# A change to a kernel

A Trainium2 kernel in raw Bass for eight cores. Each change is traced through the code before it is run; then its result is given, and at the end why.

## The inputs

From the reference program:

~~~python
kernel_name = 'mk_seq_preln_d1_jaxref_1024_75665b'
def setup_inputs(seed: int = 0):
    np.random.seed(seed)
    _w = jnp.asarray
    def _L0_attn_setup():
        import jax, jax.numpy as jnp
        import numpy as np
        HEADS = 16
        NUM_CHUNKS = 8
        key = jax.random.key(seed)
        ks = jax.random.split(key, 6)
        B, T, C = (4, 4096, 1024)
        s = 1.0 / np.sqrt(C)
        x = jax.random.normal(ks[0], (B, T, C), jnp.float32)
        Wqkv = jax.random.normal(ks[1], (3 * C, C), jnp.float32) * s
        Wout = jax.random.normal(ks[2], (C, C), jnp.float32) * s
        bout = jnp.zeros((C,), jnp.float32)
        Wl1 = jax.random.normal(ks[3], (64, 1), jnp.float32)
        bl1 = jnp.zeros((64,), jnp.float32)
        Wl2 = jax.random.normal(ks[4], (HEADS, 64), jnp.float32) * 0.125
        bl2 = jnp.zeros((HEADS,), jnp.float32)
        return dict(x=x, Wqkv=Wqkv, Wout=Wout, bout=bout, Wl1=Wl1, bl1=bl1, Wl2=Wl2, bl2=bl2)
    _L0_attn_in = _L0_attn_setup()
    def _L0_ffn_setup():
        import jax, jax.numpy as jnp
        import numpy as np
        HIDDEN_SIZE = 1024
        NUM_EXPERTS = 8
        MOE_INTERMEDIATE_SIZE = 1408
        NUM_EXPERTS_PER_TOK = 2
        SHARED_EXPERT_INTERMEDIATE_SIZE = 2816
        B, T = (2, 1024)
        W_SCALE = 0.02
        key = jax.random.key(seed)
        ks = jax.random.split(key, 8)
        H, E, I, SI = (HIDDEN_SIZE, NUM_EXPERTS, MOE_INTERMEDIATE_SIZE, SHARED_EXPERT_INTERMEDIATE_SIZE)
        return {'x': jax.random.normal(ks[0], (B, T, H), jnp.float32), 'gate_w': jax.random.normal(ks[1], (E, H), jnp.float32) * W_SCALE, 'experts_gate_up': jax.random.normal(ks[2], (E, 2 * I, H), jnp.float32) * W_SCALE, 'experts_down': jax.random.normal(ks[3], (E, H, I), jnp.float32) * W_SCALE, 'shared_gate_w': jax.random.normal(ks[4], (SI, H), jnp.float32) * W_SCALE, 'shared_up_w': jax.random.normal(ks[5], (SI, H), jnp.float32) * W_SCALE, 'shared_down_w': jax.random.normal(ks[6], (H, SI), jnp.float32) * W_SCALE, 'shared_expert_gate_w': jax.random.normal(ks[7], (1, H), jnp.float32) * W_SCALE}
    _L0_ffn_in = _L0_ffn_setup()
    _d = {
        "L0_attn_x": _L0_attn_in["x"],
        "L0_attn_Wqkv": _L0_attn_in["Wqkv"],
        "L0_attn_Wout": _L0_attn_in["Wout"],
        "L0_attn_bout": _L0_attn_in["bout"],
        "L0_attn_Wl1": _L0_attn_in["Wl1"],
        "L0_attn_bl1": _L0_attn_in["bl1"],
        "L0_attn_Wl2": _L0_attn_in["Wl2"],
        "L0_attn_bl2": _L0_attn_in["bl2"],
        "L0_ffn_gate_w": _L0_ffn_in["gate_w"],
        "L0_ffn_experts_gate_up": _L0_ffn_in["experts_gate_up"],
        "L0_ffn_experts_down": _L0_ffn_in["experts_down"],
        "L0_ffn_shared_gate_w": _L0_ffn_in["shared_gate_w"],
        "L0_ffn_shared_up_w": _L0_ffn_in["shared_up_w"],
        "L0_ffn_shared_down_w": _L0_ffn_in["shared_down_w"],
        "L0_ffn_shared_expert_gate_w": _L0_ffn_in["shared_expert_gate_w"],
    }
    _x0 = _d["L0_attn_x"]
    _d["L0_attn_x"] = jax.random.normal(jax.random.fold_in(jax.random.key(seed), 1), (8, 2048, 1024), dtype=_x0.dtype)
    del _x0
    return _d
~~~

## The kernel

This version passes the check below. Parts that the changes do not touch are left out, as marked.

~~~python
import contextlib
import numpy as np
import concourse.bass as bass
import concourse.mybir as mybir
from concourse.bass_utils import run_bass_kernel_spmd
F32 = mybir.dt.float32
BF16 = mybir.dt.bfloat16
I32 = mybir.dt.int32
U32 = mybir.dt.uint32
AF = mybir.ActivationFunctionType
ALU = mybir.AluOpType
AX = mybir.AxisListType
T = 2048
C = 1024
KC = 8
NT = 16
NP = 8
NG = 32
E = 8
I_MOE = 1408
NE = 9
NCORE = 8
NBLK = 39
SPL = 21
NPIECE = (8192, 14336, 11264)
P1 = NPIECE[0]
P2 = NPIECE[0] + NPIECE[1]
ROW = sum(NPIECE)
NW = 768
OOB = 4095
CORDER = (1, 6, 2, 5, 3, 4)
B_HI = 0
B_XL = 0
B_XN = 6144
B_WQK = 8192
B_V = 24576
B_LO = 33792
B_WOUT = B_LO
B_BOUT = B_LO + P1
B_XR = B_BOUT + 2048
B_EX = B_XR + 8192
B_XN2 = B_LO + P2
B_XT32 = B_XN2 + 4096
B_ATN = B_XT32 + 4096
B_ATT2 = B_ATN + 1024
B_XNT2 = 67584
B_WV = B_XNT2 + 8192
B_SCR = 83968
S_ATT = 0
S_XNT = 6144
S_QK = 14336
S_SQ = 17408
B_END = B_SCR + 19968
K_DE = 0
K_K128 = 8
K_BI = 23
K_LE = 62
K_ROWM = 126
K_GE = 127
K_G39 = 135
K_NT = 143
K_PT = 144
N_CST = 146
def build_nc():
    nc = bass.Bass("TRN2", target_bir_lowering=False)
    d_x = nc.dram_tensor("x", [T, C], F32, kind="ExternalInput")
    d_wqk = nc.dram_tensor("wqk", [128, 16384], F32, kind="ExternalInput")
    d_wv = nc.dram_tensor("wv", [128, 8192], F32, kind="ExternalInput")
    d_wout = nc.dram_tensor("wout", [128, 8192], F32, kind="ExternalInput")
    d_ffnw = [nc.dram_tensor(f"ffnw{q}", [NW, NPIECE[q]], F32, kind="ExternalInput")
              for q in range(3)]
    d_edw = nc.dram_tensor("edw", [256, ROW], F32, kind="ExternalInput")
    d_shw = nc.dram_tensor("shw", [256, ROW], F32, kind="ExternalInput")
    d_gw = nc.dram_tensor("gw", [128, KC * NE], F32, kind="ExternalInput")
    d_bout = nc.dram_tensor("boutp", [128, C], F32, kind="ExternalInput")
    d_idn = nc.dram_tensor("idn", [128, 128], F32, kind="ExternalInput")
    d_onesf = nc.dram_tensor("onesf", [128, 128], F32, kind="ExternalInput")
    d_ups = nc.dram_tensor("ups", [128, 128], F32, kind="ExternalInput")
    d_wl1t = nc.dram_tensor("wl1t", [1, 64], F32, kind="ExternalInput")
    d_bl1 = nc.dram_tensor("bl1c", [64, 1], F32, kind="ExternalInput")
    d_wl2t = nc.dram_tensor("wl2t", [65, 16], F32, kind="ExternalInput")
    d_cst = nc.dram_tensor("cst", [128, N_CST], F32, kind="ExternalInput")
    d_rows = nc.dram_tensor("rows0", [128, 16], I32, kind="ExternalInput")
    d_iota = nc.dram_tensor("iota0", [128, 128], F32, kind="ExternalInput")
    d_val = nc.dram_tensor("val0", [128, 192], F32, kind="ExternalInput")
    d_zero = nc.dram_tensor("zrows", [128, C], F32, kind="ExternalInput")
    d_out = nc.dram_tensor("out", [T + 128, C], F32, kind="ExternalOutput")
    d_wb = [nc.dram_tensor(f"wb{q}", [NW, NPIECE[q]], BF16) for q in range(2)] + [d_ffnw[2]]
    d_xn = nc.dram_tensor("xnd", [T + 128, C], BF16)
    BIG = nc.alloc_sbuf_tensor("big", [128, B_END], BF16)
    IDN32 = nc.alloc_sbuf_tensor("idn32", [128, 128], F32)
    ONESF = nc.alloc_sbuf_tensor("onesf_sb", [128, 128], BF16)
    IDB = nc.alloc_sbuf_tensor("idb", [128, 128], BF16)
    UPS = nc.alloc_sbuf_tensor("upss", [128, 128], BF16)
    GW = nc.alloc_sbuf_tensor("gwsb", [128, KC * NE], F32)
    LGA = nc.alloc_sbuf_tensor("lga", [128, NT * NE], F32)
    LCOL = nc.alloc_sbuf_tensor("lcols", [128, 256], F32)
    WL1T = nc.alloc_sbuf_tensor("wl1ts", [1, 64], F32)
    BL1 = nc.alloc_sbuf_tensor("bl1s", [64, 1], F32)
    WL2T = nc.alloc_sbuf_tensor("wl2ts", [65, 16], F32)
    ST1 = [nc.alloc_sbuf_tensor(f"sta{i}", [128, 18], F32) for i in range(2)]
    ST2 = [nc.alloc_sbuf_tensor(f"stb{i}", [128, 18], F32) for i in range(2)]
    MXB = [nc.alloc_sbuf_tensor(f"mxb{i}", [128, 4], F32) for i in range(2)]
    PRD = [nc.alloc_sbuf_tensor(f"prd{i}", [128, 2], F32) for i in range(2)]
    NEGB = [nc.alloc_sbuf_tensor(f"negb{i}", [128, 2], F32) for i in range(3)]
    RC = nc.alloc_sbuf_tensor("rcs", [128, 4], F32)
    PB = [nc.alloc_psum_tensor(f"pb{i}", [128, 512], F32) for i in range(8)]
    def bfv(off, n, p=128):
        return BIG[0:p, off:off + n]
    def f32v(off, nf, p=128):
        return BIG[0:p, off:off + 2 * nf].bitcast(F32)
    WQK = bfv(B_WQK, 16384)
    WV = bfv(B_WV, 8192)
    WOUT = bfv(B_WOUT, 8192)
    VB = [bfv(B_V + i * 4160, 4160) for i in range(2)]
    EXB = [bfv(B_EX + i * 1024, 1024) for i in range(4)]
    XL = [f32v(B_XL + i * 2048, 1024) for i in range(3)]
    XR = [f32v(B_XR + i * 2048, 1024) for i in range(4)]
    BOUT = f32v(B_BOUT, 1024)
    XN2 = [f32v(B_XN2 + i * 2048, 1024) for i in range(2)]
    XT32 = [f32v(B_XT32 + i * 2048, 1024) for i in range(2)]
    XN = [bfv(B_XN + i * 1024, 1024) for i in range(2)]
    ATN = [bfv(B_ATN + i * 512, 512) for i in range(2)]
    ATT = [bfv(B_SCR + S_ATT + i * 512, 512) for i in range(12)] + [
        bfv(B_ATT2 + i * 512, 512) for i in range(4)]
    XNT = [bfv(B_SCR + S_XNT + i * 4096, 4096) for i in range(2)]
    QR = [bfv(B_SCR + S_QK + i * 1024, 512) for i in range(3)]
    KR = [bfv(B_SCR + S_QK + i * 1024 + 512, 512) for i in range(3)]
    SQ = [bfv(B_SCR + S_SQ + i * 512, 512) for i in range(4)]
    XNT2 = [bfv(B_XNT2 + i * 4096, 4096) for i in range(4)]
    WS = bfv(0, B_XNT2)
    HI = B_HI
    LO = B_LO
    LOGP = f32v(B_XN2, 2048, 1)
    H1 = f32v(B_XN2 + 4096, 2048, 65)
    def sc(off, n, p=128):
        return BIG[0:p, B_SCR + off:B_SCR + off + n]
    def scf(off, nf, p=128):
        return BIG[0:p, B_SCR + off:B_SCR + off + 2 * nf].bitcast(F32)
    HR = [sc(i * 512, 512) for i in range(24)]
    SGB = [sc(12288, 512), sc(12800, 512)]
    XA = [f32v(B_XNT2 + i * 2048, 1024) for i in range(2)]
    f0 = 13312
    CST = scf(f0, N_CST)
    f0 += 2 * N_CST
    RT = []
# ... lines 147 to 150 left out
    TE = scf(f0, NBLK * 8)
# ... lines 152 to 162 left out
    EB = scf(f0, NBLK + 1)
    f0 += 80
    DE = scf(f0, NBLK + 1)
    f0 += 80
    WUP = sc(f0, 80).bitcast(U32)
    f0 += 80
    WDN = sc(f0, 80).bitcast(U32)
# ... lines 170 to 172 left out
    ROWSU = sc(f0, 32).bitcast(U32)
    ROWSI = sc(f0, 32).bitcast(I32)
    f0 += 32
    BLS = scf(f0, 32)
    f0 += 64
    SLS = scf(f0, 32)
# ... lines 179 to 181 left out
    VAL = sc(f0, 192)
    f0 += 192
    IOB = sc(f0, 128)
    f0 += 128
    IXU = sc(f0, 80).bitcast(U32)
    f0 += 80
    IXW = scf(f0, NBLK + 1)
    f0 += 80
    SELT = sc(f0, 128)
# ... lines 191 to 193 left out
    XG = [bfv(b1, 1024), bfv(b1 + 1024, 1024)] + [sc(i * 1024, 1024) for i in range(4)]
    XTB = [bfv(b1 + 2048, 1024), bfv(b1 + 3072, 1024)]
    HB = bfv(b2, I_MOE)
    HTB = bfv(b2 + 2048, I_MOE)
    YB = [f32v(b3, 1024), f32v(b3 + 2048, 1024), scf(4096, 1024), scf(6144, 1024)]
    OHS = [bfv(b1 + i * 1664, 512) for i in (0, 1)]
    OHB = [bfv(b1 + i * 1664 + 512, 4 * NBLK) for i in (0, 1)]
    TBR = [bfv(b1 + i * 1664 + 704, 24 * NBLK) for i in (0, 1)]
    def xa_of(t):
        return XA[t % 2] if t < 14 else YB[t - 14]
    def v3(ap, e=8):
        return ap.rearrange("p (t e) -> p t e", e=e)
    LG3 = v3(LGA[:], NE)
    KDE = CST[:, K_DE:K_DE + 8]
    K128 = CST[:, K_K128:K_K128 + 15]
    KBI = CST[:, K_BI:K_BI + NBLK]
    KLE = v3(CST[:, K_LE:K_LE + 64])
    KROWM = CST[:, K_ROWM:K_ROWM + 1]
    KGE = CST[:, K_GE:K_GE + 8]
    KG39 = CST[:, K_G39:K_G39 + 8]
    KNT = CST[:, K_NT:K_NT + 1]
    KPT = CST[:, K_PT:K_PT + 1]
    ORDER = [(0, 0), (0, 1), (0, 2)]
# ... lines 217 to 221 left out
    def slot(b):
        return ORDER[b][0]
    def nth(b):
        return ORDER[b][1]
    def blk(b):
        return nth(b) if slot(b) == 0 else NBLK - 1 - nth(b)
    def after(b):
        rest = [j for j in range(b + 1, NBLK) if slot(j) == slot(b)]
        return rest[0] if rest else None
    def may_need(b):
        j = blk(b)
        return range(1, min(j, 6) + 1) if slot(b) == 0 else range(max(1, j - 31), 7)
    def cols(c0, c1):
        n = -(-(c1 - c0) // 4096)
        w = (c1 - c0) // n
        return [(c0 + i * w, c0 + (i + 1) * w if i < n - 1 else c1) for i in range(n)]
    NPC = [len(cols(0, n)) for n in NPIECE]
    def xl_of(t):
        return XR[t] if t < 4 else XL[(t - 4) % 3]
    def i_c(tg, i):
        return tg * 22 + i
    def sh_base(i):
        return (HI, i) if i < 11 else (LO, i - 11)
    SLICES = [(k, q, c0, c1) for k in range(6) for q, c0, c1 in (
        (0, 0, 4096), (0, 4096, 8192), (1, 0, 3584), (1, 3584, 7168), (1, 7168, 10752),
        (1, 10752, 14336))]
    def gu_off(i, kc, up):
        q, r = i // 4, i % 4
        w = 512 if q < 2 else 384
        return q * 8192 + kc * 2 * w + up * w + r * 128
    def d_off(i):
        return NPIECE[0] + NPIECE[1] + i * 1024
# ... lines 254 to 263 left out
    def t_done(use):
        return ("xte", use[1] + 1) if use[0] == "x" else ("hte", use[1] * 3 + use[2] + 1)
    QC = ((0, 4), (4, 4), (8, 3))
    NSTEP = 36
    def at_step(t_):
        return 8 * (t_ // 4) - 8 + 2 * (t_ % 4) + (t_ < 8)
    SCHED = [("ls", 0), ("ls", 1), ("ln", 0), ("lx", 0), ("ls", 2), ("ln", 1), ("lx", 1),
# ... lines 271 to 321 left out
        SCHED.append(("step", g))
    for kind, lo, hi in (("lx", 0, NT), ("ln", 0, NT), ("ls", 0, NT)):
        assert [it[1] for it in SCHED if it[0] == kind] == list(range(lo, hi)), kind
    late = {}
    for i in range(8):
        late[i] = [("l2n", 11 + i), ("fx", 10 + i, 0), ("fx", 10 + i, 1), ("g", 9 + i)]
        late[i] = [it for it in late[i] if 0 <= it[1] < NT and it not in SCHED]
    for tg in range(4):
        for i in range(22):
            if tg == 0 and i < 4:
                SCHED += [("o", 12 + i, 0), ("o", 12 + i, 1), ("l2", 12 + i)]
            SCHED.append(("sc", tg, i))
            if i == 1 and tg:
                SCHED.append(("sd", tg - 1))
            if tg == 0:
                SCHED += late.get(i, [])
            for at, item in (((0, 8), "soft"), ((0, 12), "top2"), ((1, 4), "ranks"),
                             ((1, 6), "places"), ((1, 10), "steps")):
                if (tg, i) == at:
                    SCHED.append((item,))
# ... lines 342 to 351 left out
        (t_, hf) for t_ in range(NT) for hf in (0, 1)]
    a_uses, t7_uses = [], []
    for it in SCHED:
        k_ = it[0]
# ... lines 356 to 373 left out
    def o_bank(it):
        return PB[a_of[it] % 2] if it[1] < 12 else PB[4 + it[2]]
    def s_bank(u, hp):
        return PB[3 + (2 * u + hp) % 3]
    names = ("sIN", "sQK0", "sQK1", "sQK2", "sQK3", "sWV", "sWO", "sW", "sPA",
             "sPB", "sPC", "sLA", "sLB", "sLC", "sXL0", "sXL1", "sXL2", "sX0", "sX1", "sX2", "sX3",
             "sXR0", "sXR1", "sXR2", "sXR3", "sS20", "sS21", "sS22", "sS23", "sBO", "sXN0", "sXN1", "sZ", "sZP",
             "sCN", "sCB", "sG0", "sG1", "sG2", "sG3", "sG4", "sG5", "sID", "sUP", "sLM", "sWa0", "sWa1", "sWb0", "sWb1",
             "sWc0", "sWc1", "sSA", "sSH0", "sSH1",
             "sCV0", "sCV1", "sCV2", "sCV3", "sCV4", "sCV5",
# ... lines 384 to 390 left out
    with contextlib.ExitStack() as stack:
        S = {nm: stack.enter_context(nc.semaphore(nm)) for nm in names}
        block = stack.enter_context(nc.Block())
        @block.sync
        def _(eng):
            def load_xl(t):
                if t >= 7:
                    eng.wait_ge(S["ln1"], t - 2)
                eng.dma_start(XL[(t - 4) % 3], d_x[t * 128:(t + 1) * 128, :]
                              ).then_inc(S["sXL%d" % ((t - 4) % 3)], 16)
            def load_xr(t):
                if t >= 4:
                    eng.wait_ge(S["sS2%d" % (t % 4)], 16 * (t // 4))
                    eng.wait_ge(S["ln2"], t - 3)
                else:
                    eng.wait_ge(S["ln1"], 4)
                eng.dma_start(XR[t % 4], d_x[t * 128:(t + 1) * 128, :]
                              ).then_inc(S["sXR%d" % (t % 4)], 16)
            for t in range(4):
                eng.dma_start(XR[t], d_x[t * 128:(t + 1) * 128, :]
# ... lines 411 to 418 left out
            for it in SCHED:
                if it[0] == "ln" and 4 <= it[1] < NT - 3:
                    load_xl(it[1] + 3)
                elif it[0] == "step" and it[1] == 5:
                    eng.dma_start(BOUT, d_bout[:]).then_inc(S["sBO"], 16)
                    for t in range(4):
                        load_xr(t)
                    eng.dma_start(d_out[T:T + 128, :], d_zero[:]).then_inc(S["sZ"], 16)
                elif it[0] == "l2n" and it[1] + 4 < NT:
                    load_xr(it[1] + 4)
            eng.wait_ge(S["sg"], 1)
            eng.wait_ge(S["att"], NG)
            eng.wait_ge(S["lxe"], NT)
            eng.dma_start(CST, d_cst[:]).then_inc(S["sCN"], 16)
            eng.dma_start(ROWSI, d_rows[:]).then_inc(S["sCN"], 16)
        @block.gpsimd
        def _(eng):
# ... lines 436 to 448 left out
            eng.dma_start(UPS[:], d_ups[:]).then_inc(S["sUP"], 16)
            eng.dma_start(d_xn[T:T + 128, :], d_zero[:]).then_inc(S["sZP"], 16)
            def convert(i):
                k, q, c0, c1 = SLICES[i]
                rows = slice((CORDER[k] - 1) * 128, CORDER[k] * 128)
                eng.dma_start(d_wb[q][rows, c0:c1], d_ffnw[q][rows, c0:c1]
                              ).then_inc(S["sCV%d" % k], 16)
            def load_w(o, src, c0, c1, sem):
                for a, b in cols(c0, c1):
                    eng.dma_start(bfv(o + a, b - a), src[:, a:b]).then_inc(S[sem], 16)
            def add_shared(t):
                eng.wait_ge(S["sde"], 2 * t + 2)
                eng.indirect_dma_start(
                    d_out[:], bass.IndirectOffsetOnAxis(ap=ROWSU[:, t:t + 1], axis=0),
                    xa_of(t), None, compute_op=ALU.add).then_inc(S["sSH%d" % (t % 2)], 16)
            def square(which, g):
                i = 2 * g + which
                eng.wait_ge(S["ke" if which else "qe"], g + 1)
                if i >= 4:
                    eng.wait_ge(S["bmm"], i - 3)
                x = KR[g % 3] if which else QR[g % 3]
                eng.tensor_tensor(SQ[i % 4], x, x, ALU.mult).then_inc(S["sq"], 1)
            def bound(g):
                eng.wait_ge(S["bm"], 2 * g + 2)
                if g >= 2:
                    eng.wait_ge(S["negb"], g - 1)
                eng.tensor_tensor(PRD[g % 2][:], MXB[g % 2][:, 0:2], MXB[g % 2][:, 2:4],
                                  ALU.mult).then_inc(S["prd"], 1)
            def gather(b):
                k = blk(b)
                eng.indirect_dma_start(
                    XG[b % 6], None, d_xn[:],
                    bass.IndirectOffsetOnAxis(ap=IXU[:, k:k + 1], axis=0)
                ).then_inc(S["sG%d" % (b % 6)], 16)
            def add_bout(t):
                eng.wait_ge(S["sXR%d" % (t % 4)], 16 * (t // 4 + 1))
                eng.tensor_tensor(XR[t % 4], XR[t % 4], BOUT, ALU.add
                                  ).then_inc(S["xrb"], 1)
            conv = 0
            for it in SCHED:
# ... lines 489 to 494 left out
                elif it[0] == "step":
                    g = it[1]
                    if 7 <= g < 11:
                        if g == 7:
                            eng.wait_ge(S["sBO"], 16)
                        add_bout(g - 7)
                    if 8 <= g < 32 and g % 2 == 0:
                        eng.wait_ge(S["st"], 2 * (g - 1))
                        convert(conv)
                        conv += 1
                    if g == 24:
                        eng.wait_ge(S["ln1"], NT)
                        eng.wait_ge(S["lx"], NT)
                        load_w(HI, d_shw[0:128, :], 0, P1, "sPA")
                    if g == 32:
                        eng.wait_ge(S["kmm"], NG)
                        load_w(HI, d_shw[0:128, :], P1, P2, "sPB")
                    if g == 34:
                        eng.wait_ge(S["av"], 64)
                        load_w(HI, d_shw[0:128, :], P2, ROW, "sPC")
                elif it[0] == "o" and it[2] == 1 and 4 <= it[1] + 2 < NT:
                    add_bout(it[1] + 2)
                elif it[0] == "l2n":
                    t = it[1]
                    eng.wait_ge(S["ln2"], t + 1)
                    eng.dma_start(d_xn[t * 128:(t + 1) * 128, :], XN2[t % 2]
                                  ).then_inc(S["sXN%d" % (t % 2)], 16)
                elif it[0] == "fx" and it[2] == 1:
                    t = it[1]
                    eng.wait_ge(S["fxe"], 2 * t + 2)
                    if t >= 8:
                        eng.wait_ge(S["vmm"], 32)
                    eng.tensor_copy(
                        XNT2[t // 4].rearrange("p (c t) -> p c t", c=KC)[
# ... lines 529 to 531 left out
                elif it[0] == "sc":
                    tg, i = it[1:]
                    c = i_c(tg, i)
                    if c == 3:
                        eng.wait_ge(S["omm"], 32)
                        load_w(LO, d_shw[128:256, :], 0, P1, "sLA")
                    if c == 5:
                        eng.wait_ge(S["ln2"], NT)
                        for k in range(4):
                            eng.wait_ge(S["sS2%d" % k], 64)
                        load_w(LO, d_shw[128:256, :], P1, P2, "sLB")
                    if c == 7:
                        eng.wait_ge(S["ge"], NT)
                        eng.wait_ge(S["xc"], NT)
                        eng.wait_ge(S["sXN0"], 128)
                        eng.wait_ge(S["sXN1"], 128)
                        load_w(LO, d_shw[128:256, :], P2, ROW, "sLC")
                    if i in ((12, 14, 16, 18, 20), tuple(range(2, 20, 2)), tuple(range(2, 20, 2)), (2,))[tg]:
                        eng.wait_ge(S["sg"], c - 1)
                        convert(conv)
                        conv += 1
                    if c == 10:
                        eng.wait_ge(S["sg"], 8)
                        eng.dma_start(IOB, d_iota[:]).then_inc(S["sCB"], 16)
                        eng.dma_start(VAL, d_val[:]).then_inc(S["sCB"], 16)
                    if c == 77:
                        eng.wait_ge(S["su"], 77)
                        load_w(HI, d_edw[0:128, :], 0, P1, "sWa0")
                        load_w(HI, d_edw[0:128, :], P1, P2, "sWb0")
                        eng.wait_ge(S["tf"], 1)
                        eng.wait_ge(S["sZP"], 16)
                        gather(0)
                        gather(1)
                elif it[0] == "sd" and it[1] < 3:
                    if it[1] == 0:
                        eng.wait_ge(S["sCN"], 32)
                        eng.wait_ge(S["sZ"], 16)
                    for t in range(4):
                        add_shared(4 * it[1] + t)
            last_row = eng.to_reg(NW - 1)
            def weights(b, q):
                col = WDN[:, blk(b):blk(b) + 1] if slot(b) else WUP[:, blk(b) - 1:blk(b)]
                o = (LO if slot(b) else HI) + (0, P1, P2)[q]
                eng.indirect_dma_start(
                    WS[:, o:o + NPIECE[q]], None, d_wb[q][:],
                    bass.IndirectOffsetOnAxis(ap=col, axis=0),
                    bounds_check=last_row, oob_is_err=False
                ).then_inc(S["sW%s%d" % ("abc"[q], slot(b))], 16)
            def scatter(b):
                eng.wait_ge(S["rye"], 2 * b + 2)
                if b:
                    eng.wait_ge(S["sSA"], 16 * b)
                else:
                    eng.wait_ge(S["sSH0"], 128)
                    eng.wait_ge(S["sSH1"], 128)
                k = blk(b)
                eng.indirect_dma_start(
                    d_out[:], bass.IndirectOffsetOnAxis(ap=IXU[:, k:k + 1], axis=0),
                    YB[b % 4], None, compute_op=ALU.add).then_inc(S["sSA"], 16)
            eng.wait_ge(S["su"], 88)
            load_w(LO, d_edw[128:256, :], 0, P1, "sWa1")
# ... lines 593 to 624 left out
            def mm(out, lhsT, rhs, start, stop):
                return eng.matmul(out, lhsT, rhs, start=start, stop=stop,
                                  skip_group_check=True)
            def bank_a(use):
                i = a_of[use]
                if i >= 2:
                    eng.wait_ge(S[a_uses[i - 2][1]], a_uses[i - 2][2])
                return PB[i % 2]
            def bank_7(use):
                i = t7_of[use]
                if i:
                    eng.wait_ge(S[t7_uses[i - 1][1]], t7_uses[i - 1][2])
                return PB[7]
# ... lines 638 to 664 left out
            def bound(which, g):
                i = 2 * g + which
                if i:
                    eng.wait_ge(S["bm"], i)
                eng.wait_ge(S["sq"], i + 1)
                if i == 0:
                    eng.wait_ge(S["sW"], 16)
                mm(PB[2][:], ONESF[:], SQ[i % 4], True, True).then_inc(S["bmm"], 1)
# ... lines 673 to 708 left out
            def turn(g):
                o = bank_7(("at", g))[:].bitcast(BF16)
                eng.wait_ge(S["atn"], 2 * g + 2)
                for t in range(4):
                    m = eng.transpose(o[:, t * 128:(t + 1) * 128],
                                      ATN[g % 2][:, t * 128:(t + 1) * 128], IDB[:])
                m.then_inc(S["atm"], 1)
            def v_unit(s_, j):
                t, hf = j // 2, j % 2
                b = bank_a(("v", s_, j))
                eng.wait_ge(S["lxe"], 4 * s_ + t + 1)
                eng.wait_ge(S["sWV"], 32)
                for kc in range(KC):
                    o = kc * 1024 + hf * 512
                    x0 = kc * 512 + t * 128
                    m = mm(b[:], XNT[s_ % 2][:, x0:x0 + 128], WV[:, o:o + 512],
                           kc == 0, kc == KC - 1)
                m.then_inc(S["vmm"], 1)
# ... lines 727 to 796 left out
            def ranks():
                eng.wait_ge(S["rsel"], 1)
                eng.wait_ge(S["sde"], 8)
                eng.wait_ge(S["sUP"], 16)
                mm(PB[4][:, 0:128], UPS[:], SELT, True, False)
                for s_ in range(1, 16):
                    n = (16 - s_) * 8
                    mm(PB[4][:, s_ * 8:128], ONESF[:], SELT[:, 0:n], False, s_ == 15)
                for t in range(16):
                    m = mm(PB[4][:, 128:136], ONESF[:], SELT[:, t * 8:(t + 1) * 8],
                           t == 0, t == 15)
                m.then_inc(S["rrk"], 1)
            def table(n):
                eng.wait_ge(S["tbd"], n + 1)
                if n == 0:
                    eng.wait_ge(S["sde"], 16)
                for i in range(4):
                    m = mm(PB[4][:, 0:6 * NBLK], OHS[n % 2][:, i * 128:(i + 1) * 128],
                           TBR[n % 2][:, i * 6 * NBLK:(i + 1) * 6 * NBLK],
                           n + i == 0, n == 7 and i == 3)
                m.then_inc(S["tm"], 1)
# ... lines 818 to 876 left out
            def t_bank(use):
                i = t_of[use]
                if i >= 2:
                    nm, val = t_done(t_uses[i - 2])
                    eng.wait_ge(S[nm], val)
                else:
                    eng.wait_ge(S["sde"], 32)
                return PB[4 + i % 2][:].bitcast(BF16)
            def x_t(b):
                o = t_bank(("x", b))
                eng.wait_ge(S["sG%d" % (b % 6)], 16 * (b // 6 + 1))
                for kc in range(KC):
                    m = eng.transpose(o[:, kc * 128:(kc + 1) * 128],
                                      XG[b % 6][:, kc * 128:(kc + 1) * 128], IDB[:])
                m.then_inc(S["xt"], 1)
            def h_t(b, q):
                o = t_bank(("h", b, q))
                eng.wait_ge(S["rh"], 3 * b + q + 1)
                c0, nq = QC[q]
                for i in range(nq):
                    m = eng.transpose(o[:, i * 128:(i + 1) * 128],
                                      HB[:, (c0 + i) * 128:(c0 + i + 1) * 128], IDB[:])
                m.then_inc(S["ht"], 1)
# ... lines 900 to 951 left out
        def _(eng):
            def act(out, in_, func, bias=0.0, scale=1.0):
                return eng.activation(out, in_, func, bias=bias, scale=scale)
            def norm(out, x, st):
                act(st[:, 16:17], st[:, 15:16], AF.Ln)
                eng.drain()
                act(st[:, 16:17], st[:, 16:17], AF.Exp, scale=-0.5)
                eng.drain()
                act(st[:, 17:18], st[:, 14:15], AF.Identity, scale=st[:, 16:17])
                eng.drain()
                return act(out, x, AF.Identity, bias=st[:, 17:18], scale=st[:, 16:17])
            def lam_a(part):
                if part == 0:
                    eng.wait_ge(S["ip1"], 1)
                    act(LOGP, LOGP, AF.Ln).then_inc(S["logp"], 1)
                elif part == 1:
                    eng.wait_ge(S["sLM"], 48)
                    for i in range(4):
                        eng.wait_ge(S["l1"], i + 1)
                        act(H1[0:64, i * 512:(i + 1) * 512], PB[3 + i][0:64, :], AF.Relu,
                            bias=BL1[:]).then_inc(S["rel"], 1)
                else:
                    eng.wait_ge(S["l2"], 1)
                    act(LCOL[:], PB[3][:, 0:256], AF.Exp, scale=-1.0).then_inc(S["lexp"], 1)
            for it in SCHED:
                k_ = it[0]
                if k_ == "lam":
                    lam_a(it[1])
                elif k_ == "ln":
                    t_ = it[1]
                    eng.wait_ge(S["ls"], t_ + 1)
                    if t_ >= 2:
                        eng.wait_ge(S["lx"], t_ - 1)
                    norm(XN[t_ % 2], xl_of(t_), ST1[t_ % 2]).then_inc(S["ln1"], 1)
                elif k_ == "q":
                    g = it[1]
                    eng.wait_ge(S["qmm"], g + 1)
                    if g >= 3:
                        eng.wait_ge(S["st"], 2 * (g - 3) + 2)
                        eng.wait_ge(S["sq"], 2 * (g - 3) + 1)
                    act(QR[g % 3], PB[a_of[it] % 2][:], AF.Copy, scale=0.125
                        ).then_inc(S["qe"], 1)
                elif k_ == "st":
                    g, c = it[1], it[2]
                    s_, p, u = g // 8, g % 8, 2 * g + c
                    if u == 0:
                        eng.wait_ge(S["lcol"], 1)
                    eng.wait_ge(S["st"], u + 1)
                    eng.wait_ge(S["negb"], g + 1)
                    if u >= 4:
                        eng.wait_ge(S["av"], u - 3)
                    for hp in (0, 1):
                        for kt in (0, 1):
# ... lines 1005 to 1020 left out
                elif k_ == "l2n":
                    t_ = it[1]
                    eng.wait_ge(S["l2s"], t_ + 1)
                    if t_ >= 2:
                        eng.wait_ge(S["fx"], 2 * (t_ - 1))
                        eng.wait_ge(S["sXN%d" % (t_ % 2)], 16 * (t_ // 2))
                    else:
                        eng.wait_ge(S["l2"], 1)
                    eng.dma_start(d_out[t_ * 128:(t_ + 1) * 128, :], XR[t_ % 4]
                                  ).then_inc(S["sS2%d" % (t_ % 4)], 16)
                    norm(XN2[t_ % 2], XR[t_ % 4], ST2[t_ % 2]).then_inc(S["ln2"], 1)
                elif k_ == "fx":
                    t_, hf = it[1], it[2]
                    eng.wait_ge(S["fx"], 2 * t_ + hf + 1)
                    if t_ >= 2:
                        eng.wait_ge(S["gmm"], t_ - 1)
# ... lines 1037 to 1044 left out
                elif k_ == "soft":
                    eng.wait_ge(S["ge"], NT)
                    eng.wait_ge(S["rd1"], 1)
                    act(SGT, LG3[:, :, 8], AF.Exp, scale=-1.0).then_inc(S["rsg"], 1)
                    act(EX, T1, AF.Exp).then_inc(S["rex"], 1)
                elif k_ == "sc":
                    c = i_c(*it[1:])
                    eng.wait_ge(S["sg"], c + 1)
                    if c >= 2:
                        eng.wait_ge(S["sh"], c - 1)
                    act(SGB[c % 2], PB[c % 2][:], AF.Silu).then_inc(S["ssil"], 1)
            def x_evict(b):
                eng.wait_ge(S["xt"], b + 1)
                if b >= 2:
                    eng.wait_ge(S["ru"], 3 * (b - 1))
                elif b == 1:
                    eng.wait_ge(S["su"], 88)
                eng.copy(XTB[b % 2], PB[4 + t_of[("x", b)] % 2][:].bitcast(BF16)
                         ).then_inc(S["xte"], 1)
# ... lines 1064 to 1078 left out
        def _(eng):
            def tt_(out, a, b, op):
                return eng.tensor_tensor(out, a, b, op)
            def ts1(out, a, s, op):
                return eng.tensor_single_scalar(out, a, s, op)
            def red(out, a, op):
                return eng.tensor_reduce(out, a, AX.X, op)
            def over_t(a):
                return a.unsqueeze(1).broadcast_to((128, 16, 8))
            def over_e(a):
                return a.unsqueeze(2).broadcast_to((128, 16, 8))
            def over_b(a):
                return a.unsqueeze(1).broadcast_to((128, NBLK, 8))
            def over_be(a):
                return a[:, 0:NBLK].unsqueeze(2).broadcast_to((128, NBLK, 8))
            def norm_stats(x, st):
                eng.bn_stats(st[:, 0:6], x[:, 0:512])
                eng.bn_stats(st[:, 6:12], x[:, 512:1024])
                eng.drain()
                eng.bn_aggr(st[:, 12:14], st[:, 0:12])
                eng.drain()
                ts1(st[:, 14:15], st[:, 12:13], -1.0, ALU.mult)
                return ts1(st[:, 15:16], st[:, 13:14], 1e-5, ALU.add)
            SC3, T13, OH13, OH23, POS3, EX3 = [
                v3(a) for a in (SC, T1, OH1, OH2, POS, EX)]
            def top2():
                eng.wait_ge(S["rsg"], 1)
                ts1(SM16, SGT, 1.0, ALU.add)
# ... lines 1107 to 1246 left out
            def s_sum(i):
                t, hf = i // 2, i % 2
                eng.wait_ge(S["sd"], i + 1)
                if 2 <= t < 14:
                    eng.wait_ge(S["sSH%d" % (t % 2)], 16 * (t // 2))
                ts1(xa_of(t)[:, hf * 512:(hf + 1) * 512], PB[4 + i % 4][:],
                    SGT[:, t:t + 1], ALU.mult).then_inc(S["sde"], 1)
            for it in SCHED:
                k_ = it[0]
                if k_ == "lam":
                    if it[1] == 0:
                        eng.wait_ge(S["iota"], 1)
                        ts1(LOGP, LOGP, 1.0, ALU.add).then_inc(S["ip1"], 1)
                        eng.memset(H1[64:65, :], 1.0).then_inc(S["hone"], 1)
                        for i in (0, 1):
# ... lines 1262 to 1268 left out
                elif k_ == "ls":
# ... lines 1270 to 1274 left out
                    if t_ >= 2:
                        eng.wait_ge(S["ln1"], t_ - 1)
                    norm_stats(xl_of(t_), ST1[t_ % 2]).then_inc(S["ls"], 1)
                elif k_ == "lx":
                    t_ = it[1]
                    s_, t = t_ // 4, t_ % 4
                    eng.wait_ge(S["lx"], t_ + 1)
                    if s_ >= 2:
                        eng.wait_ge(S["kmm"], 8 * (s_ - 1))
                        eng.wait_ge(S["vmm"], 8 * (s_ - 1))
                    eng.tensor_copy(
                        XNT[s_ % 2].rearrange("p (c t) -> p c t", c=KC)[
# ... lines 1287 to 1289 left out
                elif k_ == "k":
                    g = it[1]
                    eng.wait_ge(S["kmm"], g + 1)
                    if g >= 3:
                        eng.wait_ge(S["st"], 2 * (g - 3) + 2)
                        eng.wait_ge(S["sq"], 2 * (g - 3) + 2)
                    eng.tensor_copy(KR[g % 3], PB[a_of[it] % 2][:]).then_inc(S["ke"], 1)
                elif k_ in ("bq", "bk"):
                    g = it[1]
                    i = 2 * g + (k_ == "bk")
                    o = 2 * (k_ == "bk")
                    eng.wait_ge(S["bmm"], i + 1)
                    if g >= 2:
                        eng.wait_ge(S["prd"], g - 1)
# ... lines 1304 to 1306 left out
                elif k_ == "av":
                    g, c = it[1], it[2]
                    eng.wait_ge(S["av"], 2 * g + c + 1)
                    if g >= 2:
                        eng.wait_ge(S["atm"], g - 1)
# ... lines 1312 to 1327 left out
                elif k_ == "v":
                    s_, j = it[1], it[2]
                    t, hf = j // 2, j % 2
                    eng.wait_ge(S["vmm"], 8 * s_ + j + 1)
                    if s_ >= 2:
                        eng.wait_ge(S["av"], 16 * (s_ - 1))
                    o = t * 1040 + hf * 520
                    eng.tensor_copy(
# ... lines 1336 to 1338 left out
                elif k_ == "o":
                    t_, hf = it[1], it[2]
                    eng.wait_ge(S["omm"], 2 * t_ + hf + 1)
                    eng.wait_ge(S["xrb"], t_ + 1)
                    x = XR[t_ % 4][:, hf * 512:(hf + 1) * 512]
                    tt_(x, o_bank(it)[:], x, ALU.add).then_inc(S["x2"], 1)
                elif k_ == "l2":
                    t_ = it[1]
                    if t_ >= 2:
                        eng.wait_ge(S["ln2"], t_ - 1)
                    eng.drain()
                    norm_stats(XR[t_ % 4], ST2[t_ % 2]).then_inc(S["l2s"], 1)
                elif k_ == "soft":
                    eng.wait_ge(S["ge"], NT)
                    eng.wait_ge(S["sCN"], 32)
                    red(MX1, LG3[:, :, 0:8], ALU.max)
# ... lines 1355 to 1366 left out
                elif k_ == "sc":
                    c = i_c(*it[1:])
                    eng.wait_ge(S["su"], c + 1)
                    eng.wait_ge(S["ssil"], c + 1)
                    if c >= 24:
                        eng.wait_ge(S["sd"], 8 * ((c - 24) // 22 + 1))
                    tt_(HR[c % 24], SGB[c % 2], PB[2 + c % 2][:], ALU.mult
                        ).then_inc(S["sh"], 1)
                elif k_ == "sd":
                    for j in range(8):
                        s_sum(it[1] * 8 + j)
            def h_evict(b, q):
                c0, nq = QC[q]
                eng.wait_ge(S["ht"], 3 * b + q + 1)
                if b:
                    eng.wait_ge(S["rd"], 2 * b)
                eng.tensor_copy(HTB[:, c0 * 128:(c0 + nq) * 128],
                                PB[4 + t_of[("h", b, q)] % 2][:].bitcast(BF16)[:, 0:nq * 128]
                                ).then_inc(S["hte"], 1)
            def h_mul(b, q):
                k = 3 * b + q
                c0, nq = QC[q]
                eng.wait_ge(S["ru"], k + 1)
                eng.wait_ge(S["rsil"], k + 1)
                if k >= 3:
                    eng.wait_ge(S["ht"], k - 2)
                tt_(HB[:, c0 * 128:(c0 + nq) * 128], SGB[k % 2][:, 0:nq * 128],
                    PB[1 + 2 * (k % 2)][:, 0:nq * 128], ALU.mult).then_inc(S["rh"], 1)
            def y_evict(b):
                k = blk(b)
                for hf in (0, 1):
                    eng.wait_ge(S["rd"], 2 * b + hf + 1)
                    if b >= 4:
                        eng.wait_ge(S["sSA"], 16 * (b - 3))
                    elif b < 2:
                        eng.wait_ge(S["sSH%d" % b], 128)
                    ts1(YB[b % 4][:, hf * 512:(hf + 1) * 512], PB[6 + hf][:],
                        IXW[:, k:k + 1], ALU.mult).then_inc(S["rye"], 1)
# ... lines 1405 to 1417 left out
_NC_CACHE = {}
def _get_nc():
    if "nc" not in _NC_CACHE:
        _NC_CACHE["nc"] = build_nc()
    return _NC_CACHE["nc"]
def _chunked_fm(a):
    k, o = a.shape
    return np.ascontiguousarray(
        a.reshape(k // 128, 128, o).transpose(1, 0, 2).reshape(128, -1))
# ... lines 1427 to 1441 left out
    for hf in (0, 1):
        cols = slice(hf * I_MOE, (hf + 1) * I_MOE)
# ... lines 1444 to 1487 left out
def unpack_out(o):
    return o[0:T]
def kernel(**inputs):
    in_maps = prep_in_maps(inputs)
    nc = _get_nc()
    res = run_bass_kernel_spmd(nc, in_maps, core_ids=list(range(NCORE)))
    outs = [np.ascontiguousarray(unpack_out(np.asarray(res.results[b]["out"])))
            for b in range(NCORE)]
    return np.stack(outs, axis=0).astype(np.float32)
~~~

## The check

Each version is built for the chip and then run in the instruction-level simulator with its race detector on. The run must end, and the outputs must be finite and agree with the reference within bounds. A version can fail by a data race, a semaphore race, a deadlock, NaN or inf, wrong values, a read of memory that it has not written, or a refusal by the build. The simulator fills memory that was never written with NaN and refuses most reads of bytes that still belong to an earlier tile.

## Change 1, to the kernel above

~~~diff
--- before.py
+++ after.py
@@ -128,6 +128,14 @@
     KR = [bfv(B_SCR + S_QK + i * 1024 + 512, 512) for i in range(3)]
     SQ = [bfv(B_SCR + S_SQ + i * 512, 512) for i in range(4)]
     XNT2 = [bfv(B_XNT2 + i * 4096, 4096) for i in range(4)]
+    XD = [f32v(B_SCR + o, 1024) for o in (S_XNT, S_XNT + 2048, S_XNT + 4096, S_SQ)]
+    ST3 = nc.alloc_sbuf_tensor("stc", [128, 72], F32)
+    def xr_of(t):
+        return XR[t % 4] if t < 12 else XD[t - 12]
+    def st2_of(t):
+        return ST2[t % 2] if t < 12 else ST3[:, (t - 12) * 18:(t - 11) * 18]
+    def sem_xr(t):
+        return ("sXR%d" % (t % 4), 16 * (t // 4 + 1)) if t < 12 else ("sXD%d" % (t - 12), 16)
     WS = bfv(0, B_XNT2)
     HI = B_HI
     LO = B_LO
@@ -322,20 +330,21 @@
         SCHED.append(("step", g))
     for kind, lo, hi in (("lx", 0, NT), ("ln", 0, NT), ("ls", 0, NT)):
         assert [it[1] for it in SCHED if it[0] == kind] == list(range(lo, hi)), kind
-    late = {}
-    for i in range(8):
-        late[i] = [("l2n", 11 + i), ("fx", 10 + i, 0), ("fx", 10 + i, 1), ("g", 9 + i)]
-        late[i] = [it for it in late[i] if 0 <= it[1] < NT and it not in SCHED]
+    SCHED += [("o", 12, 0), ("o", 12, 1), ("l2", 12), ("l2n", 11), ("g", 10),
+              ("o", 13, 0), ("o", 13, 1), ("l2", 13), ("o", 14, 0), ("o", 14, 1), ("l2", 14),
+              ("fx", 11, 0), ("fx", 11, 1), ("o", 15, 0), ("o", 15, 1), ("l2", 15), ("lr",)]
+    late = {0: [("l2n", 12), ("g", 11)], 1: [("l2n", 13), ("fx", 12, 0)], 2: [("fx", 12, 1)],
+            3: [("l2n", 14), ("fx", 13, 0), ("g", 12)], 4: [("fx", 13, 1)],
+            5: [("l2n", 15), ("fx", 14, 0), ("g", 13)], 6: [("fx", 14, 1)],
+            7: [("fx", 15, 0), ("g", 14)], 8: [("fx", 15, 1)], 9: [("g", 15)]}
     for tg in range(4):
         for i in range(22):
-            if tg == 0 and i < 4:
-                SCHED += [("o", 12 + i, 0), ("o", 12 + i, 1), ("l2", 12 + i)]
             SCHED.append(("sc", tg, i))
             if i == 1 and tg:
                 SCHED.append(("sd", tg - 1))
             if tg == 0:
                 SCHED += late.get(i, [])
-            for at, item in (((0, 8), "soft"), ((0, 12), "top2"), ((1, 4), "ranks"),
+            for at, item in (((0, 12), "soft"), ((0, 16), "top2"), ((1, 4), "ranks"),
                              ((1, 6), "places"), ((1, 10), "steps")):
                 if (tg, i) == at:
                     SCHED.append((item,))
@@ -377,7 +386,7 @@
         return PB[3 + (2 * u + hp) % 3]
     names = ("sIN", "sQK0", "sQK1", "sQK2", "sQK3", "sWV", "sWO", "sW", "sPA",
              "sPB", "sPC", "sLA", "sLB", "sLC", "sXL0", "sXL1", "sXL2", "sX0", "sX1", "sX2", "sX3",
-             "sXR0", "sXR1", "sXR2", "sXR3", "sS20", "sS21", "sS22", "sS23", "sBO", "sXN0", "sXN1", "sZ", "sZP",
+             "sXD0", "sXD1", "sXD2", "sXD3", "sXR0", "sXR1", "sXR2", "sXR3", "sS20", "sS21", "sS22", "sS23", "sBO", "sXN0", "sXN1", "sZ", "sZP",
              "sCN", "sCB", "sG0", "sG1", "sG2", "sG3", "sG4", "sG5", "sID", "sUP", "sLM", "sWa0", "sWa1", "sWb0", "sWb1",
              "sWc0", "sWc1", "sSA", "sSH0", "sSH1",
              "sCV0", "sCV1", "sCV2", "sCV3", "sCV4", "sCV5",
@@ -398,6 +407,13 @@
                     eng.wait_ge(S["ln1"], t - 2)
                 eng.dma_start(XL[(t - 4) % 3], d_x[t * 128:(t + 1) * 128, :]
                               ).then_inc(S["sXL%d" % ((t - 4) % 3)], 16)
+            def load_xd(t):
+                eng.wait_ge(S["kmm"], 24 if t < 14 else 32)
+                eng.wait_ge(S["vmm"], 24 if t < 14 else 32)
+                if t == 15:
+                    eng.wait_ge(S["bmm"], 2 * NG)
+                eng.dma_start(XD[t - 12], d_x[t * 128:(t + 1) * 128, :]
+                              ).then_inc(S["sXD%d" % (t - 12)], 16)
             def load_xr(t):
                 if t >= 4:
                     eng.wait_ge(S["sS2%d" % (t % 4)], 16 * (t // 4))
@@ -424,11 +440,16 @@
                     for t in range(4):
                         load_xr(t)
                     eng.dma_start(d_out[T:T + 128, :], d_zero[:]).then_inc(S["sZ"], 16)
-                elif it[0] == "l2n" and it[1] + 4 < NT:
+                elif it[0] == "l2n" and it[1] + 4 < 12:
                     load_xr(it[1] + 4)
+                elif it[0] == "step" and it[1] in (27, 33):
+                    for t in (12, 13) if it[1] == 27 else (14, 15):
+                        load_xd(t)
             eng.wait_ge(S["sg"], 1)
             eng.wait_ge(S["att"], NG)
             eng.wait_ge(S["lxe"], NT)
+            eng.wait_ge(S["ln2"], NT)
+            eng.wait_ge(S["sS23"], 64)
             eng.dma_start(CST, d_cst[:]).then_inc(S["sCN"], 16)
             eng.dma_start(ROWSI, d_rows[:]).then_inc(S["sCN"], 16)
         @block.gpsimd
@@ -481,8 +502,9 @@
                     bass.IndirectOffsetOnAxis(ap=IXU[:, k:k + 1], axis=0)
                 ).then_inc(S["sG%d" % (b % 6)], 16)
             def add_bout(t):
-                eng.wait_ge(S["sXR%d" % (t % 4)], 16 * (t // 4 + 1))
-                eng.tensor_tensor(XR[t % 4], XR[t % 4], BOUT, ALU.add
+                nm, val = sem_xr(t)
+                eng.wait_ge(S[nm], val)
+                eng.tensor_tensor(xr_of(t), xr_of(t), BOUT, ALU.add
                                   ).then_inc(S["xrb"], 1)
             conv = 0
             for it in SCHED:
@@ -506,12 +528,9 @@
                         eng.wait_ge(S["ln1"], NT)
                         eng.wait_ge(S["lx"], NT)
                         load_w(HI, d_shw[0:128, :], 0, P1, "sPA")
-                    if g == 32:
+                    if g >= 32:
                         eng.wait_ge(S["kmm"], NG)
-                        load_w(HI, d_shw[0:128, :], P1, P2, "sPB")
-                    if g == 34:
-                        eng.wait_ge(S["av"], 64)
-                        load_w(HI, d_shw[0:128, :], P2, ROW, "sPC")
+                        load_w(HI, d_shw[0:128, :], *cols(P1, P2)[g - 32], "sPB")
                 elif it[0] == "o" and it[2] == 1 and 4 <= it[1] + 2 < NT:
                     add_bout(it[1] + 2)
                 elif it[0] == "l2n":
@@ -532,15 +551,18 @@
                 elif it[0] == "sc":
                     tg, i = it[1:]
                     c = i_c(tg, i)
-                    if c == 3:
+                    if c == 1:
                         eng.wait_ge(S["omm"], 32)
                         load_w(LO, d_shw[128:256, :], 0, P1, "sLA")
-                    if c == 5:
+                    if c == 7:
                         eng.wait_ge(S["ln2"], NT)
                         for k in range(4):
                             eng.wait_ge(S["sS2%d" % k], 64)
                         load_w(LO, d_shw[128:256, :], P1, P2, "sLB")
-                    if c == 7:
+                    if c == 9:
+                        eng.wait_ge(S["av"], 64)
+                        load_w(HI, d_shw[0:128, :], P2, ROW, "sPC")
+                    if c == 11:
                         eng.wait_ge(S["ge"], NT)
                         eng.wait_ge(S["xc"], NT)
                         eng.wait_ge(S["sXN0"], 128)
@@ -552,6 +574,7 @@
                         conv += 1
                     if c == 10:
                         eng.wait_ge(S["sg"], 8)
+                        eng.wait_ge(S["sS23"], 64)
                         eng.dma_start(IOB, d_iota[:]).then_inc(S["sCB"], 16)
                         eng.dma_start(VAL, d_val[:]).then_inc(S["sCB"], 16)
                     if c == 77:
@@ -1026,9 +1049,25 @@
                         eng.wait_ge(S["sXN%d" % (t_ % 2)], 16 * (t_ // 2))
                     else:
                         eng.wait_ge(S["l2"], 1)
-                    eng.dma_start(d_out[t_ * 128:(t_ + 1) * 128, :], XR[t_ % 4]
+                    eng.dma_start(d_out[t_ * 128:(t_ + 1) * 128, :], xr_of(t_)
                                   ).then_inc(S["sS2%d" % (t_ % 4)], 16)
-                    norm(XN2[t_ % 2], XR[t_ % 4], ST2[t_ % 2]).then_inc(S["ln2"], 1)
+                    if t_ < 12:
+                        norm(XN2[t_ % 2], xr_of(t_), st2_of(t_)).then_inc(S["ln2"], 1)
+                    else:
+                        st = st2_of(t_)
+                        act(XN2[t_ % 2], xr_of(t_), AF.Identity, bias=st[:, 17:18],
+                            scale=st[:, 16:17]).then_inc(S["ln2"], 1)
+                elif k_ == "lr":
+                    eng.wait_ge(S["l2s"], NT)
+                    st = ST3[:].rearrange("p (t c) -> p t c", c=18)
+                    act(st[:, :, 16], st[:, :, 15], AF.Ln)
+                    eng.drain()
+                    act(st[:, :, 16], st[:, :, 16], AF.Exp, scale=-0.5)
+                    eng.drain()
+                    for t in range(4):
+                        act(st[:, t, 17:18], st[:, t, 14:15], AF.Identity,
+                            scale=st[:, t, 16:17])
+                    eng.drain()
                 elif k_ == "fx":
                     t_, hf = it[1], it[2]
                     eng.wait_ge(S["fx"], 2 * t_ + hf + 1)
@@ -1340,14 +1379,14 @@
                     t_, hf = it[1], it[2]
                     eng.wait_ge(S["omm"], 2 * t_ + hf + 1)
                     eng.wait_ge(S["xrb"], t_ + 1)
-                    x = XR[t_ % 4][:, hf * 512:(hf + 1) * 512]
+                    x = xr_of(t_)[:, hf * 512:(hf + 1) * 512]
                     tt_(x, o_bank(it)[:], x, ALU.add).then_inc(S["x2"], 1)
                 elif k_ == "l2":
                     t_ = it[1]
-                    if t_ >= 2:
+                    if 2 <= t_ < 12:
                         eng.wait_ge(S["ln2"], t_ - 1)
                     eng.drain()
-                    norm_stats(XR[t_ % 4], ST2[t_ % 2]).then_inc(S["l2s"], 1)
+                    norm_stats(xr_of(t_), st2_of(t_)).then_inc(S["l2s"], 1)
                 elif k_ == "soft":
                     eng.wait_ge(S["ge"], NT)
                     eng.wait_ge(S["sCN"], 32)
@@ -1370,6 +1409,10 @@
                     eng.wait_ge(S["ssil"], c + 1)
                     if c >= 24:
                         eng.wait_ge(S["sd"], 8 * ((c - 24) // 22 + 1))
+                    elif c == 12:
+                        eng.wait_ge(S["ln2"], NT)
+                        for k in range(4):
+                            eng.wait_ge(S["sS2%d" % k], 64)
                     tt_(HR[c % 24], SGB[c % 2], PB[2 + c % 2][:], ALU.mult
                         ).then_inc(S["sh"], 1)
                 elif k_ == "sd":
~~~

### Trace

**1. Inventory, hunk by hunk.**
- New views `XD[0..3]` in scratch, the tensor `ST3` (288 B per partition), and the selectors `xr_of`, `st2_of`, `sem_xr`.
- SCHED tail: `o`/`l2` 12–15 move ahead of `sc`, a new item `lr`, an explicit `late`, `soft` and `top2` four chunks later.
- Semaphores `sXD0`–`sXD3`.
- Sync: `load_xd` at steps 27 and 33; `load_xr` stops at tile 11; CST also waits for `ln2` and `sS23`.
- Pool: `add_bout` uses the selectors. sPB splits over steps 32–35, sPC moves to c=9, sLA to 1, sLB to 7, sLC to 11, and IOB/VAL gain a wait.
- ACT: `l2n` splits at tile 12; `lr` is new.
- DVE: `o` and `l2` use the selectors; a wait is added before HR chunk 12.

**2. Space and addresses.** BIG is 103936 × 2 = 207872 B. The other printed SBUF tensors add 3868 B: 512+768+288+576+1024+256+4+64+144+144+32+16+24+16. With ST3 the total is 212028 B. The Trainium skill's SBUF page gives about 208 KiB usable, or 212992 B. Rounding every tensor up to 32 B adds 292 B, giving 212320 B, which still fits. In scratch elements, XD0 is 6144–8192, XD1 8192–10240, XD2 10240–12288 and XD3 17408–19456. XD0 and XD1 fill XNT[0], XD2 is the first half of XNT[1], and XD3 is exactly the four SQ buffers.

**3. Can an XD load hit live attention data?** XNT[0] last serves s_=2. The load of tiles 12 and 13 waits for `kmm` and `vmm` ≥ 24, which is eight K groups and eight V units for each of s_=0,1,2. XNT[1] last serves s_=3, and tile 14 waits for 32 of both. Tile 15 also waits for `bmm` ≥ 64, the last matmul reading SQ, and each `bound` waits for the matching `sq`, so Pool's writes are also behind it. The Q reads are in `q_or_k`, partly left out. Matmuls complete in program order, so `kmm` covers Q if Q of a group is issued first; `square` and `bound` number Q before K, and that order is not printed for PE. The XNT overwrite closes on the printed counts, with that reservation.

**4. Does sync block something that its own wait needs?** At step 27 sync needs K groups 0–23 and V of s_=2. Tiles 8–11 need attention groups 16–23, so `o 10`, where Pool calls `add_bout(12)`, logically follows that work. At step 33, tile 14 is issued before the `bmm` wait of tile 15. After step 33 sync owes nothing to attention: `load_xr` ends with `load_xr(11)` at `l2n 7`. Pool asks for XD2 at `o 12` and XD3 at `o 13`, both after every step. Lines 271–321 of SCHED are left out. No cycle appears.

**5. Does the tail omit an item?** It lists o and l2 12–15, l2n 11–15, fx 11–15 and g 10–15. The old `late` started with fx 10 and g 9 under a filter `it not in SCHED`. The new one counts on both having been scheduled earlier, in the left-out lines. This cannot be settled from the page. Were either absent, SCHED would lack an item. It stays a residual risk, not a finding.

**6. Run the tail's waits.**
- l2n 11: `fx` ≥ 20, `sXN1` ≥ 80 (tiles 1,3,5,7,9).
- l2n 12: `fx` ≥ 22, `sXN0` ≥ 96 (six stores).
- l2n 13: `fx` ≥ 24; fx 11 precedes it.
- l2n 14: `fx` ≥ 26; fx 12 is at chunks 1 and 2, l2n 14 at 3.
- l2n 15: `fx` ≥ 28; fx 13 is at 3 and 4, l2n 15 at 5.

For ACT's eviction, fx 12 needs `gmm` ≥ 11 (g 10 done), fx 13 needs 12 (g 11 at chunk 0), fx 14 needs 13 (g 12 at 3), fx 15 needs 14 (g 13 at 5). Every producer is earlier. The bank-7 chain is derived from SCHED, so it follows the new order.

**7. Does `lr` wait for something behind it?** It needs `l2s` = 16. DVE's `l2` 12–15 no longer waits for `ln2`, and needs none, since each tile has its own 18 columns of ST3. The adds need `xrb` 13–16: tiles 14 and 15 come from Pool at `o 12` and `o 13`, and DVE's `o 14` follows. So `lr` completes without l2n 12. The operands are legal: `st[:, :, 16]` is [128,4] with step 18, and scale and bias are [128,1] columns. Ln, Exp and the four products are separated by drains, and a drain ends the item before l2n 12 reads columns 16 and 17. The formula equals `norm`. The banks PB[4], PB[5] for these four tiles are guarded in `out_proj`, partly left out.

**8. When is XD overwritten?** HR[12..23] is 6144–12288. DVE waits before c=12 for `ln2` = 16 (ACT's read) and all four `sS2` = 64 (the stores). Chunks 0–11 end at 6144, SGB occupies 12288–13312, and neither touches XD. XD3 starts at 17408, past the end of the routing scratch. CST and ROWSI wait for `ln2` and `sS23` ≥ 64; tile 15 stores on sS23. Pool's IOB and VAL wait for sS23 at c=10, and Pool already waited for `ln2` at c=7. DVE's `soft` waits for `sCN` 32, and ACT's waits for `rd1`, which comes from DVE's soft work. Some offsets and writers are in the left-out lines, but the printed gates precede `soft`.

**9. Are shared counters ambiguous?** Stores of tiles 8 and 12 can now be in flight together on sS20. The DMA page warns that intermediate values of a shared semaphore mean nothing. The intermediate waits are in `load_xr` for t ≤ 11, at most 32. For t=8 only stores 0 and 4 exist by then, because store 8 needs that load. The remaining waits are at 64, the full total. No wait can be met by a wrong increment.

**10. Weights on Pool.** `cols(8192, 22528)` gives four pieces of 3584, one for each of steps 32–35, so sPB still gets 64. sPC is issued at c=9 after `av` 64; the shared down pass is first at c=23. sLA at c=1 precedes its use at i=11. sLB at c=7 waits for `ln2` 16, satisfied by l2n 15 at chunk 5, and serves i=15. sLC at c=11 waits for `ge`, `xc` and sXN; g 15 is at chunk 9 and fx 15 ends at 8. Chunk 12 is the first DVE position that depends on all of this, and nothing earlier needs it.

**11. Router order.** `soft` at 12 follows g 15 at 9. `top2` at 16 precedes `sd 0` at c=23, where SGT is read, and `ranks` at (1,4).

**12. Weighing.** No printed line gives a fault. The riskiest new access is the write of XD3 over SQ. It is closed by `eng.wait_ge(S["bmm"], 2 * NG)` on the way in. The residual risk is the left-out part of SCHED (fx 10, g 9). The forecast is that the version should pass.

Verdict before the run: it passes the check (chance of passing: 77 in 100).

### Result

The version passed the check. It also gave the right result on a Trainium2 chip.

## Why change 1 passed

A near version failed with a data race:

~~~text
RaceCondition: Single-core race (core 0)
WRITE(big) without proper synchronization with prior op READ(big) which is DVE instruction #563, but this WRITE is only synchronized with DVE instructions through #554. The current op is SDMA packets on HWDGE queue of SP (qSPDynamicHW) engines 0,1,2,3,4,5,6,7,8,9,10,11,12,13,14,15 (#39 on engine 0).
Prior Instruction I-14839 : DVE BNStats out=[dt.float32@stc_set+60:[[72, 128], [1, 6]]] in=[dt.float32@big_set+48640:[[51968, 128], [1, 512]]] 
[cut]
~~~

From that version to this one:

~~~diff
--- before.py
+++ after.py
@@ -129,5 +129,5 @@
     SQ = [bfv(B_SCR + S_SQ + i * 512, 512) for i in range(4)]
     XNT2 = [bfv(B_XNT2 + i * 4096, 4096) for i in range(4)]
-    XD = [f32v(B_SCR + S_XNT + i * 2048, 1024) for i in range(4)]
+    XD = [f32v(B_SCR + o, 1024) for o in (S_XNT, S_XNT + 2048, S_XNT + 4096, S_SQ)]
     ST3 = nc.alloc_sbuf_tensor("stc", [128, 72], F32)
     def xr_of(t):
@@ -411,4 +411,6 @@
                 eng.wait_ge(S["kmm"], 24 if t < 14 else 32)
                 eng.wait_ge(S["vmm"], 24 if t < 14 else 32)
+                if t == 15:
+                    eng.wait_ge(S["bmm"], 2 * NG)
                 eng.dma_start(XD[t - 12], d_x[t * 128:(t + 1) * 128, :]
                               ).then_inc(S["sXD%d" % (t - 12)], 16)
@@ -447,4 +449,6 @@
             eng.wait_ge(S["att"], NG)
             eng.wait_ge(S["lxe"], NT)
+            eng.wait_ge(S["ln2"], NT)
+            eng.wait_ge(S["sS23"], 64)
             eng.dma_start(CST, d_cst[:]).then_inc(S["sCN"], 16)
             eng.dma_start(ROWSI, d_rows[:]).then_inc(S["sCN"], 16)
@@ -571,4 +575,5 @@
                     if c == 10:
                         eng.wait_ge(S["sg"], 8)
+                        eng.wait_ge(S["sS23"], 64)
                         eng.dma_start(IOB, d_iota[:]).then_inc(S["sCB"], 16)
                         eng.dma_start(VAL, d_val[:]).then_inc(S["sCB"], 16)
~~~

The easiest place to break is the fourth residual tile, XD[3]. In the near version it was `S_XNT + 3 * 2048`, scratch elements 12288–14336. That range covers both SGB buffers (12288–13312) and the start of the routing scratch, where CST holds 13312–13604.

The message fits this. `big_set+48640` counts fp32, so it is element 97280, which is scratch 13312: the second half of the old XD[3]. `stc_set+60` is tile 15's second group of statistics. The DVE BNStats read these bytes, and an SP DMA wrote some of them with no wait that ordered the write after that read. The message does not name that DMA's source line; it is likely the CST load, which then waited only for `sg`, `att` and `lxe`, and none of these follows the last `l2`.

In this version `XD = [f32v(B_SCR + o, 1024) for o in (..., S_SQ)]` puts tile 15 at 17408–19456, clear of CST and SGB. In addition `eng.wait_ge(S["ln2"], NT)` orders the SP loads after tile 15's statistics: `ln2` 16 follows `lr`, which waits for `l2s` 16. `eng.wait_ge(S["sS23"], 64)` orders them after its store. The wait alone would not have saved the old address: ACT writes SGB from chunk 0, and `l2n` 15 comes at chunk 5 (not run). The rule is the code's addresses and waits, with the message's overlap.

The trace in hindsight. The forecast was right. Step 8 decided it: it gave the SGB range, HR[12..23] and the `ln2` and `sS23` gates on the SP loads.

Step 10 is false in "Chunk 12 is the first DVE position that depends on all of this, and nothing earlier needs it". Chunk 11 already uses sLA's weights, as the same step says, and DVE's printed added wait at chunk 12 names only `ln2` and `sS2`.

Step 8's claims that XD3 starts past the end of the routing scratch and that `rd1` comes from DVE's soft work rest on left-out lines. So do step 3's Q-before-K order and step 5's fx 10 and g 9. The pass settles that no hang follows from step 5 and that the build has the space added up in step 2.

To carry over. When a kernel parks late tiles in reused scratch, list each tile's byte range against every later writer of that scratch, DMA loads of constants included, and check that each overlapping writer waits for the tile's last read.
